# Last tile's tail reworked: layer sums gathered without identity matmuls, final activations split between ScalarE and VectorE

A Trainium2 kernel in raw Bass, reviewed for correctness before it was run.

## The reference

~~~python
import numpy as np
import jax
import jax.numpy as jnp
def _softmax(x, axis=-1):
    return jax.nn.softmax(x, axis=axis)
def _gelu(x):
    return jax.nn.gelu(x, approximate=True)
def _silu(x):
    return jax.nn.silu(x)
def _sigmoid(x):
    return jax.nn.sigmoid(x)
def _layernorm(x, axis=-1, eps=1e-05):
    m = jnp.mean(x, axis=axis, keepdims=True)
    v = jnp.var(x, axis=axis, keepdims=True)
    return (x - m) / jnp.sqrt(v + eps)
def _scatter_add(tgt, idx, src, axis=0):
    return tgt.at[idx].add(src)
def _segment_sum(src, seg, n):
    return jax.ops.segment_sum(src, seg, n)
kernel_name = 'mk_dlrm_tower_d1_rec_r8_8725f2'
def setup_inputs(seed: int=0):
    np.random.seed(seed)
    _w = jnp.asarray
    def _rec_inputs():
        import jax
        import jax.numpy as jnp
        _tk = jax.random.key(seed)
        dense_ctx = jax.random.normal(jax.random.fold_in(_tk, 190), (1024, 16), jnp.float32)
        ids = jnp.stack([jax.random.randint(jax.random.fold_in(_tk, 200 + f), (1024,), 0, v, jnp.int32) for f, v in enumerate([1250, 1000, 1000, 1000, 125000, 1250, 12500, 1000, 1000, 12500, 1000, 12500, 12500, 12500, 1000, 1250, 1000, 125000, 1250, 1000, 12500, 12500, 12500, 1250, 125000, 1000, 125000, 1000, 12500, 125000, 1250, 1000])], axis=1)
        tbl_0 = 0.05 * jax.random.normal(jax.random.fold_in(_tk, 500 + 0), (1250, 16), jnp.float32)
        tbl_1 = 0.05 * jax.random.normal(jax.random.fold_in(_tk, 500 + 1), (1000, 16), jnp.float32)
        tbl_2 = 0.05 * jax.random.normal(jax.random.fold_in(_tk, 500 + 2), (1000, 16), jnp.float32)
        tbl_3 = 0.05 * jax.random.normal(jax.random.fold_in(_tk, 500 + 3), (1000, 16), jnp.float32)
        tbl_4 = 0.05 * jax.random.normal(jax.random.fold_in(_tk, 500 + 4), (125000, 16), jnp.float32)
        tbl_5 = 0.05 * jax.random.normal(jax.random.fold_in(_tk, 500 + 5), (1250, 16), jnp.float32)
        tbl_6 = 0.05 * jax.random.normal(jax.random.fold_in(_tk, 500 + 6), (12500, 16), jnp.float32)
        tbl_7 = 0.05 * jax.random.normal(jax.random.fold_in(_tk, 500 + 7), (1000, 16), jnp.float32)
        tbl_8 = 0.05 * jax.random.normal(jax.random.fold_in(_tk, 500 + 8), (1000, 16), jnp.float32)
        tbl_9 = 0.05 * jax.random.normal(jax.random.fold_in(_tk, 500 + 9), (12500, 16), jnp.float32)
        tbl_10 = 0.05 * jax.random.normal(jax.random.fold_in(_tk, 500 + 10), (1000, 16), jnp.float32)
        tbl_11 = 0.05 * jax.random.normal(jax.random.fold_in(_tk, 500 + 11), (12500, 16), jnp.float32)
        tbl_12 = 0.05 * jax.random.normal(jax.random.fold_in(_tk, 500 + 12), (12500, 16), jnp.float32)
        tbl_13 = 0.05 * jax.random.normal(jax.random.fold_in(_tk, 500 + 13), (12500, 16), jnp.float32)
        tbl_14 = 0.05 * jax.random.normal(jax.random.fold_in(_tk, 500 + 14), (1000, 16), jnp.float32)
        tbl_15 = 0.05 * jax.random.normal(jax.random.fold_in(_tk, 500 + 15), (1250, 16), jnp.float32)
        tbl_16 = 0.05 * jax.random.normal(jax.random.fold_in(_tk, 500 + 16), (1000, 16), jnp.float32)
        tbl_17 = 0.05 * jax.random.normal(jax.random.fold_in(_tk, 500 + 17), (125000, 16), jnp.float32)
        tbl_18 = 0.05 * jax.random.normal(jax.random.fold_in(_tk, 500 + 18), (1250, 16), jnp.float32)
        tbl_19 = 0.05 * jax.random.normal(jax.random.fold_in(_tk, 500 + 19), (1000, 16), jnp.float32)
        tbl_20 = 0.05 * jax.random.normal(jax.random.fold_in(_tk, 500 + 20), (12500, 16), jnp.float32)
        tbl_21 = 0.05 * jax.random.normal(jax.random.fold_in(_tk, 500 + 21), (12500, 16), jnp.float32)
        tbl_22 = 0.05 * jax.random.normal(jax.random.fold_in(_tk, 500 + 22), (12500, 16), jnp.float32)
        tbl_23 = 0.05 * jax.random.normal(jax.random.fold_in(_tk, 500 + 23), (1250, 16), jnp.float32)
        tbl_24 = 0.05 * jax.random.normal(jax.random.fold_in(_tk, 500 + 24), (125000, 16), jnp.float32)
        tbl_25 = 0.05 * jax.random.normal(jax.random.fold_in(_tk, 500 + 25), (1000, 16), jnp.float32)
        tbl_26 = 0.05 * jax.random.normal(jax.random.fold_in(_tk, 500 + 26), (125000, 16), jnp.float32)
        tbl_27 = 0.05 * jax.random.normal(jax.random.fold_in(_tk, 500 + 27), (1000, 16), jnp.float32)
        tbl_28 = 0.05 * jax.random.normal(jax.random.fold_in(_tk, 500 + 28), (12500, 16), jnp.float32)
        tbl_29 = 0.05 * jax.random.normal(jax.random.fold_in(_tk, 500 + 29), (125000, 16), jnp.float32)
        tbl_30 = 0.05 * jax.random.normal(jax.random.fold_in(_tk, 500 + 30), (1250, 16), jnp.float32)
        tbl_31 = 0.05 * jax.random.normal(jax.random.fold_in(_tk, 500 + 31), (1000, 16), jnp.float32)
        _rk = jax.random.fold_in(_tk, 7)
        W_top1 = 0.0693375 * jax.random.normal(jax.random.fold_in(_tk, 801), (208, 512), jnp.float32)
        W_top2 = 0.0441942 * jax.random.normal(jax.random.fold_in(_tk, 802), (512, 256), jnp.float32)
        W_top3 = 0.0625 * jax.random.normal(jax.random.fold_in(_tk, 803), (256, 1), jnp.float32)
        b_top1 = jnp.zeros((512,), jnp.float32)
        b_top2 = jnp.zeros((256,), jnp.float32)
        return (dense_ctx, ids, tbl_0, tbl_1, tbl_2, tbl_3, tbl_4, tbl_5, tbl_6, tbl_7, tbl_8, tbl_9, tbl_10, tbl_11, tbl_12, tbl_13, tbl_14, tbl_15, tbl_16, tbl_17, tbl_18, tbl_19, tbl_20, tbl_21, tbl_22, tbl_23, tbl_24, tbl_25, tbl_26, tbl_27, tbl_28, tbl_29, tbl_30, tbl_31, W_top1, b_top1, W_top2, b_top2, W_top3)
    dense_ctx, ids, tbl_0, tbl_1, tbl_2, tbl_3, tbl_4, tbl_5, tbl_6, tbl_7, tbl_8, tbl_9, tbl_10, tbl_11, tbl_12, tbl_13, tbl_14, tbl_15, tbl_16, tbl_17, tbl_18, tbl_19, tbl_20, tbl_21, tbl_22, tbl_23, tbl_24, tbl_25, tbl_26, tbl_27, tbl_28, tbl_29, tbl_30, tbl_31, W_top1, b_top1, W_top2, b_top2, W_top3 = _rec_inputs()
    def _L0_rec_setup():
        import jax, jax.numpy as jnp
        import numpy as np
        B, M, D = (2048, 32, 16)
        LAYERS = [64, 64, 64]
        key = jax.random.key(seed)
        ks = jax.random.split(key, 4)
        inp = {'embeddings': jax.random.normal(ks[0], (B, M, D), dtype=jnp.float32)}
        hk_1 = M
        for i, hk in enumerate(LAYERS):
            scale = (2.0 / (M * hk_1 + hk)) ** 0.5
            inp[f'W{i}'] = jax.random.normal(ks[i + 1], (M, hk_1, hk), dtype=jnp.float32) * scale
            hk_1 = hk
        return inp
    _L0_rec_all = _L0_rec_setup()
    _L0_rec_in = {k: v for k, v in _L0_rec_all.items() if k in ('W0', 'W1', 'W2')}
    del _L0_rec_all
    return {'dense_ctx': dense_ctx, 'ids': ids, 'tbl_0': tbl_0, 'tbl_1': tbl_1, 'tbl_2': tbl_2, 'tbl_3': tbl_3, 'tbl_4': tbl_4, 'tbl_5': tbl_5, 'tbl_6': tbl_6, 'tbl_7': tbl_7, 'tbl_8': tbl_8, 'tbl_9': tbl_9, 'tbl_10': tbl_10, 'tbl_11': tbl_11, 'tbl_12': tbl_12, 'tbl_13': tbl_13, 'tbl_14': tbl_14, 'tbl_15': tbl_15, 'tbl_16': tbl_16, 'tbl_17': tbl_17, 'tbl_18': tbl_18, 'tbl_19': tbl_19, 'tbl_20': tbl_20, 'tbl_21': tbl_21, 'tbl_22': tbl_22, 'tbl_23': tbl_23, 'tbl_24': tbl_24, 'tbl_25': tbl_25, 'tbl_26': tbl_26, 'tbl_27': tbl_27, 'tbl_28': tbl_28, 'tbl_29': tbl_29, 'tbl_30': tbl_30, 'tbl_31': tbl_31, 'W_top1': W_top1, 'b_top1': b_top1, 'W_top2': W_top2, 'b_top2': b_top2, 'W_top3': W_top3, 'L0_rec_W0': _L0_rec_in['W0'], 'L0_rec_W1': _L0_rec_in['W1'], 'L0_rec_W2': _L0_rec_in['W2']}
def reference(dense_ctx, ids, tbl_0, tbl_1, tbl_2, tbl_3, tbl_4, tbl_5, tbl_6, tbl_7, tbl_8, tbl_9, tbl_10, tbl_11, tbl_12, tbl_13, tbl_14, tbl_15, tbl_16, tbl_17, tbl_18, tbl_19, tbl_20, tbl_21, tbl_22, tbl_23, tbl_24, tbl_25, tbl_26, tbl_27, tbl_28, tbl_29, tbl_30, tbl_31, W_top1, b_top1, W_top2, b_top2, W_top3, L0_rec_W0, L0_rec_W1, L0_rec_W2):
    import jax
    import jax.numpy as jnp
    def _L0_rec_ref(embeddings, W0, W1, W2):
        import jax, jax.numpy as jnp
        import numpy as np
        B, M, D = (2048, 32, 16)
        LAYERS = [64, 64, 64]
        x0 = embeddings
        xk = x0
        outs = []
        for W in (W0, W1, W2):
            xk = jax.nn.relu(jnp.einsum('bmd,bhd,mhk->bkd', x0, xk, W))
            outs.append(jnp.sum(xk, axis=2))
        return jnp.concatenate(outs, axis=1)
    e = jnp.stack([tbl_0[ids[:, 0]], tbl_1[ids[:, 1]], tbl_2[ids[:, 2]], tbl_3[ids[:, 3]], tbl_4[ids[:, 4]], tbl_5[ids[:, 5]], tbl_6[ids[:, 6]], tbl_7[ids[:, 7]], tbl_8[ids[:, 8]], tbl_9[ids[:, 9]], tbl_10[ids[:, 10]], tbl_11[ids[:, 11]], tbl_12[ids[:, 12]], tbl_13[ids[:, 13]], tbl_14[ids[:, 14]], tbl_15[ids[:, 15]], tbl_16[ids[:, 16]], tbl_17[ids[:, 17]], tbl_18[ids[:, 18]], tbl_19[ids[:, 19]], tbl_20[ids[:, 20]], tbl_21[ids[:, 21]], tbl_22[ids[:, 22]], tbl_23[ids[:, 23]], tbl_24[ids[:, 24]], tbl_25[ids[:, 25]], tbl_26[ids[:, 26]], tbl_27[ids[:, 27]], tbl_28[ids[:, 28]], tbl_29[ids[:, 29]], tbl_30[ids[:, 30]], tbl_31[ids[:, 31]]], axis=1)
    z = _L0_rec_ref(e, L0_rec_W0, L0_rec_W1, L0_rec_W2)
    z = z.reshape(z.shape[0], -1)
    h = jnp.concatenate([z, dense_ctx], axis=1)
    h = jnp.maximum(h @ W_top1 + b_top1, 0.0)
    h = jnp.maximum(h @ W_top2 + b_top2, 0.0)
    y = h @ W_top3
    return y
_drawn_inputs = setup_inputs
def setup_inputs(seed=0):
    import zlib
    import numpy as np
    out = dict(_drawn_inputs(seed))
    spreads = {'b_top1': (0.0, 2.0), 'b_top2': (0.0, 0.8)}
    factors = {'tbl_0': 8.0,
     'tbl_1': 8.0,
     'tbl_2': 8.0,
     'tbl_3': 8.0,
     'tbl_4': 8.0,
     'tbl_5': 8.0,
     'tbl_6': 8.0,
     'tbl_7': 8.0,
     'tbl_8': 8.0,
     'tbl_9': 8.0,
     'tbl_10': 8.0,
     'tbl_11': 8.0,
     'tbl_12': 8.0,
     'tbl_13': 8.0,
     'tbl_14': 8.0,
     'tbl_15': 8.0,
     'tbl_16': 8.0,
     'tbl_17': 8.0,
     'tbl_18': 8.0,
     'tbl_19': 8.0,
     'tbl_20': 8.0,
     'tbl_21': 8.0,
     'tbl_22': 8.0,
     'tbl_23': 8.0,
     'tbl_24': 8.0,
     'tbl_25': 8.0,
     'tbl_26': 8.0,
     'tbl_27': 8.0,
     'tbl_28': 8.0,
     'tbl_29': 8.0,
     'tbl_30': 8.0,
     'tbl_31': 8.0,
     'L0_rec_W0': 3.611,
     'L0_rec_W1': 8.0,
     'L0_rec_W2': 8.0,
     'dense_ctx': 7.51}
    for name, (base, spread) in spreads.items():
        noise = np.random.default_rng([zlib.crc32(name.encode()), seed]).standard_normal(out[name].shape)
        drawn = base * np.exp(spread * noise) if base else spread * noise
        out[name] = jnp.asarray(drawn.astype(out[name].dtype))
    for name, factor in factors.items():
        out[name] = (out[name] * factor).astype(out[name].dtype)
    return out
~~~

## The kernel before

This version passed the check below.

~~~python
from contextlib import ExitStack
import numpy as np
import concourse.bass as bass
from concourse import mybir
F32 = mybir.dt.float32
I32 = mybir.dt.int32
U32 = mybir.dt.uint32
ALU = mybir.AluOpType
ACT = mybir.ActivationFunctionType
AX_X = mybir.AxisListType.X
P = 128
FIELDS = 32
DIM = 16
BATCH = 1024
MAPS = 64
SAMPLES = 64
COLS = SAMPLES * DIM
HALF = 512
SH = SAMPLES // 2
STREAMS = BATCH // SAMPLES
TB = 2 * SAMPLES
TILES = BATCH // TB
GROUPS = P // FIELDS
GATHERS = SAMPLES // GROUPS
ROWS = 2 * FIELDS
NCH = FIELDS * MAPS // P
BASES = [1, 5, 9, 13, 0, 2, 3, 4, 6, 7, 8, 10, 11, 12, 14, 15]
L0CH = 4
H1, H2 = 512, 256
DENSE = 16
ZD_ROWS = MAPS + DENSE
Y_ROW = 96
ZSUM_COPIES = 6
ZD_BUFS = 3
ZG_BUFS = 4
DMA_RING = 8192
CHUNKS = {(0, 0): [(4, 0)], (0, 1): [(4, 0), (10, 2)], (0, 2): [(12, 4)],
          (1, 0): [(4, 0)], (1, 1): [(14, 2)], (1, 2): [(4, 1), (9, 2)]}
CHUNKS_AT = {(0, 1): [(14, 2)], (0, 2): [(6, 1), (8, 1)], (STREAMS - 1, 2): [(12, 4)]}
ORDER = [(0, 0, 0), (0, 1, 0), (1, 0, 0), (0, 2, 0), (1, 1, 0), (0, 2, 1)]
for _t in range(1, TILES):
    ORDER += [(2 * _t - 1, 2, 0), (2 * _t, 0, 0), (2 * _t - 1, 2, 1), (2 * _t, 1, 0), (2 * _t + 1, 0, 0),
              (2 * _t, 1, 1), (2 * _t + 1, 1, 0), (2 * _t, 2, 0)]
ORDER += [(STREAMS - 1, 2, 0)]
SUMS_AFTER = {0: 5, 1: 5, 2: 4}
GATHERS_FIRST = 24
GATHERS_EARLY = 8
GATHERS_AFTER = {(0, 1, 1): [3, 3], (1, 1, 0): [3, 3], (0, 2, 0): [3, 3, 2, 2], (1, 2, 0): [3], (1, 2, 1): [3, 4]}
GATHERS_AFTER_AT = {(0, 1, 0): [4, 7], (0, 2, 0): [3], (1, 1, 0): [3, 4], (0, 2, 1): [7],
                    (STREAMS - 1, 2, 0): [0, 0, 0, 0]}
GATHERS_MORE = {(2 * t, 1, 1): 3 for t in range(1, 6)}
def chunks(stream, layer):
    return CHUNKS_AT.get((stream, layer), CHUNKS[stream % 2, layer])
class Plan:
    def __init__(self):
        self.dve, self.pool, self.merged = [], [], []
        nd = ng = 0
        for stream, layer, part in ORDER:
            parts = chunks(stream, layer)
            first = sum(map(sum, parts[:part]))
            split = first + parts[part][0]
            n = split + parts[part][1]
            step = 1 if (stream, layer) == (0, 0) else 2
            dve = [("dve", nd + i, j, min(step, split - j)) for i, j in enumerate(range(first, split, step))]
            pool = [("pool", ng + i, j, 1) for i, j in enumerate(range(split, n))]
            merged, taken = [], 0
            for i, item in enumerate(dve):
                merged.append(item)
                while taken < len(pool) and (taken + 1) * len(dve) <= (i + 1) * (len(pool) + 1):
                    merged.append(pool[taken])
                    taken += 1
            self.dve.append(dve)
            self.pool.append(pool)
            self.merged.append(merged + pool[taken:])
            nd += len(dve)
            ng += len(pool)
PLAN = Plan()
def last_part(q):
    stream, layer, part = ORDER[q]
    return part == len(chunks(stream, layer)) - 1
def end_of(stream, layer):
    return ORDER.index((stream, layer, len(chunks(stream, layer)) - 1))
def by_act(stream, layer):
    if stream < 2:
        return layer == 2
    return (layer > 0 or stream % 2 == 1) and (stream, layer) != (STREAMS - 1, 2)
def sums_to(stream, layer):
    return sum(last_part(q) and not by_act(*ORDER[q][:2]) for q in range(end_of(stream, layer) + 1))
def act_sums_to(stream, layer):
    return sum(last_part(q) and by_act(*ORDER[q][:2]) for q in range(end_of(stream, layer) + 1))
def phase_before(stream, layer):
    if layer > 0:
        return stream, layer - 1
    return (stream - 2, 2) if stream > 1 else None
def sums_at():
    items = [(q, x) for q in range(len(ORDER)) for x in range(len(PLAN.dve[q]))]
    at = {}
    for q, (stream, layer, _) in enumerate(ORDER):
        if last_part(q) and not by_act(stream, layer):
            i = items.index((q, len(PLAN.dve[q]) - 1)) + SUMS_AFTER[layer]
            at[q] = items[i] if i < len(items) else None
    return at
def evacuations(stream, layer):
    return sum(last_part(q) and ORDER[q][1] < 2 for q in range(end_of(stream, layer) + 1))
def build_cin_tower(nc, ids, dense_t, tables, w0a, w0b, w12, wtop1, btop1, wtop2, btop2, wtop3, eye, out):
    with ExitStack() as ctx:
        def sb(name, shape, dt=F32):
            return ctx.enter_context(nc.sbuf_tensor(name, shape, dt))
        def psum(name, shape):
            return ctx.enter_context(nc.psum_tensor(name, shape, F32))
        def sem(name):
            return ctx.enter_context(nc.semaphore(name))
        rolled = sb("rolled", [P, 2, NCH, COLS])
        zd = sb("zd", [P, ZD_BUFS, 2, COLS])
        zg = sb("zg", [P, ZG_BUFS, COLS])
        xk_sb = sb("xk_sb", [P, 2, COLS])
        base = sb("base", [P, COLS])
        relu_ab = sb("relu_ab", [P, 2, HALF])
        emb = sb("emb", [P, 2, GATHERS * DIM])
        ids_sb = sb("ids_sb", [P, 1 + STREAMS * GATHERS], I32)
        index = sb("index", [P, STREAMS * GATHERS], I32)
        w0 = sb("w0", [P, L0CH + 1, MAPS])
        w12_sb = sb("w12_sb", [P, 2, NCH, MAPS])
        wt1a = sb("wt1a", [P, H1])
        wt1b = sb("wt1b", [ZD_ROWS, H1])
        wt2 = sb("wt2", [P, H1 // P, H2])
        wt3 = sb("wt3", [P, H2 // P])
        bt1 = sb("bt1", [P, H1 // P])
        bt2 = sb("bt2", [P, H2 // P])
        eye_sb = sb("eye_sb", [P, P])
        zpart = sb("zpart", [P, 2, 3, 2, SH])
        z01 = sb("z01", [P, TB])
        z2d_y = sb("z2d_y", [P, BATCH])
        h1 = sb("h1", [P, H1 // P, TB])
        h2 = sb("h2", [P, H2 // P, TB])
        z2d, y_sb = z2d_y[0:ZD_ROWS, :], z2d_y[Y_ROW:Y_ROW + 1, :]
        w0rev = zg[:, 0, 0:L0CH * MAPS].rearrange("p (j k) -> p j k", k=MAPS)
        acc = psum("acc", [P, 3, HALF])
        xk_ps = psum("xk_ps", [P, 2, COLS])
        stage = acc[:, 2, :]
        mlp = psum("mlp", [P, HALF])
        y_bank = mlp[0:1, 2 * TB:3 * TB]
        scratch = nc.dram_tensor("x0_scratch", [STREAMS, ROWS, COLS], F32, kind="Internal").ap()
        first_ids_in = sem("first_ids_in")
        later_ids_in = sem("later_ids_in")
        first_index = sem("first_index")
        later_index = sem("later_index")
        w0_in = sem("w0_in")
        w0_ready = sem("w0_ready")
        const_in = sem("const_in")
        const_count = 16 * 10
        gathered = [sem("gathered_a"), sem("gathered_b")]
        scratch_in = [sem("scratch_a_in"), sem("scratch_b_in")]
        base_in = sem("base_in")
        rolled_in = [[sem(f"rolled_{'ab'[s]}{j}_in") for j in range(NCH)] for s in range(2)]
        base_ps = sem("base_ps")
        squares_ready = sem("squares_ready")
        zd_ready = sem("zd_ready")
        zd_used = sem("zd_used")
        zg_ready = sem("zg_ready")
        zg_used = sem("zg_used")
        xk_ps_ready = sem("xk_ps_ready")
        xk_sb_ready = sem("xk_sb_ready")
        relu_ready = sem("relu_ready")
        reduced = sem("reduced")
        summed = sem("summed")
        zsum_sb = sem("zsum_sb")
        h1_done = sem("h1_done")
        h1_sb = sem("h1_sb")
        h2_done = sem("h2_done")
        h2_sb = sem("h2_sb")
        y_done = sem("y_done")
        y_ready = sem("y_ready")
        last_z01_done = sem("last_z01_done")
        last_z01_sb = sem("last_z01_sb")
        last_z2_done = sem("last_z2_done")
        last_z2_sb = sem("last_z2_sb")
        last_h1_done = sem("last_h1_done")
        last_h1_sb = sem("last_h1_sb")
        last_h2_done = sem("last_h2_done")
        last_h2_sb = sem("last_h2_sb")
        out_done = sem("out_done")
        block = ctx.enter_context(nc.Block())
        def repeated(x, w):
            return bass.AP(x.tensor, x.offset, [x.ap[0], [0, w], x.ap[-1]])
        def bank_of(stream, layer):
            return 2 if layer == 0 else stream % 2
        def by_half(x):
            return x.rearrange("p (s h b) -> p s h b", s=2, h=2)
        last_h1_bank = [xk_ps[:, 0, 0:TB], xk_ps[:, 0, HALF:HALF + TB], stage[:, 0:TB], acc[:, 0, 0:TB]]
        last_h2_bank = [mlp[:, 0:TB], acc[:, 1, 0:TB]]
        last_y_bank = xk_ps[0:1, 0, 0:TB]
        @block.sync
        def _(sp):
            def store_scratch(i):
                sp.wait_ge(gathered[i % 2], 16 * GATHERS * (i // 2 + 1))
                for copy in range(2):
                    sp.dma_start(scratch[i, copy * FIELDS:(copy + 1) * FIELDS, :].rearrange(
                        "f (g c) -> (f g) c", g=GROUPS), emb[:, i % 2, :]).then_inc(scratch_in[i % 2], 16)
            def rows_from(first, i, step):
                return bass.AP(scratch.tensor, scratch.offset + (i * ROWS + first) * COLS,
                               [[COLS, FIELDS], [step * COLS, GROUPS], [1, COLS]])
            def load_stream(i):
                s = i % 2
                sp.wait_ge(scratch_in[s], 32 * (i // 2 + 1))
                if i > 0:
                    if i == 1:
                        sp.wait_ge(zd_ready, len(PLAN.dve[0]))
                    else:
                        sp.wait_ge(base_ps, 2 * (i - 1))
                    sp.wait_ge(squares_ready, i)
                sp.dma_start(base[:, :], rows_from(0, i, 0)).then_inc(base_in, 16)
                user = (i - 2, 2) if i > 1 else (i, 1)
                items = [x for q in range(len(ORDER)) if ORDER[q][:2] == user for x in PLAN.merged[q]]
                for who, n, first, w in sorted(items, key=lambda item: item[2] >= L0CH):
                    if i > 1:
                        sp.wait_ge(zd_ready if who == "dve" else zg_ready, n + 1)
                    for j in range(first, first + w):
                        sp.dma_start(rolled[:, s, j, :], rows_from(BASES[j], i, 1)).then_inc(rolled_in[s][j], 16)
            sp.dma_start(ids_sb[:, 0:1 + GATHERS], ids[:, 0:1 + GATHERS]).then_inc(first_ids_in, 16)
            sp.dma_start(ids_sb[:, 1 + GATHERS:], ids[:, 1 + GATHERS:]).then_inc(later_ids_in, 16)
            sp.dma_start(w0[:, :, :], w0a).then_inc(w0_in, 16)
            sp.dma_start(w0rev, w0b).then_inc(w0_in, 16)
            sp.dma_start(w12_sb[:, 0, :, :], w12[0]).then_inc(const_in, 16)
            sp.dma_start(w12_sb[:, 1, :, :], w12[1]).then_inc(const_in, 16)
            sp.dma_start(eye_sb[:, :], eye).then_inc(const_in, 16)
            sp.dma_start(wt1a[:, :], wtop1[0:P, :]).then_inc(const_in, 16)
            sp.dma_start(wt1b[:, :], wtop1[P:P + ZD_ROWS, :]).then_inc(const_in, 16)
            sp.dma_start(wt2[:, :, :], wtop2.rearrange("(c p) n -> p c n", p=P)).then_inc(const_in, 16)
            sp.dma_start(wt3[:, :], wtop3).then_inc(const_in, 16)
            sp.dma_start(bt1[:, :], btop1).then_inc(const_in, 16)
            sp.dma_start(bt2[:, :], btop2).then_inc(const_in, 16)
            sp.dma_start(z2d[MAPS:ZD_ROWS, :], dense_t).then_inc(const_in, 16)
            for i in range(STREAMS):
                store_scratch(i)
                load_stream(i)
            sp.wait_ge(y_ready, TILES)
            sp.dma_start(out.rearrange("b o -> o b"), y_sb[:, :]).then_inc(out_done, 16)
            sp.wait_ge(out_done, 16)
        @block.gpsimd
        def _(pool):
            def gather(g):
                i, c = g // GATHERS, g % GATHERS
                if c == 0:
                    if i == 1:
                        pool.wait_ge(later_index, 1)
                    if i > 1:
                        pool.wait_ge(scratch_in[i % 2], 32 * (i // 2))
                pool.indirect_dma_start(emb[:, i % 2, c * DIM:(c + 1) * DIM], None, tables,
                                        bass.IndirectOffsetOnAxis(index[:, g:g + 1].bitcast(U32), 0)
                                        ).then_inc(gathered[i % 2], 16)
            def product(q, n, j):
                stream, layer, _ = ORDER[q]
                s = stream % 2
                if n >= ZG_BUFS:
                    pool.wait_ge(zg_used, n - ZG_BUFS + 1)
                if layer == 1:
                    pool.wait_ge(rolled_in[s][j], 16 * (stream // 2 + 1))
                nc.gpsimd.tensor_tensor(zg[:, n % ZG_BUFS, :], rolled[:, s, j, :], xk_sb[:, s, :],
                                        ALU.mult).then_inc(zg_ready, 1)
            total = STREAMS * GATHERS
            pool.wait_ge(first_index, 1)
            done = 0
            def gathers(n):
                nonlocal done
                for g in range(done, min(total, done + n)):
                    gather(g)
                    done = g + 1
            gathers(GATHERS_FIRST)
            pool.wait_ge(zd_ready, len(PLAN.dve[0]))
            gathers(GATHERS_EARLY)
            for q, (stream, layer, part) in enumerate(ORDER):
                if PLAN.pool[q]:
                    pool.wait_ge(xk_sb_ready, 4 * evacuations(*phase_before(stream, layer)))
                for x, (_, n, j, _) in enumerate(PLAN.pool[q]):
                    product(q, n, j)
                    gathers(GATHERS_AFTER_AT.get(ORDER[q], GATHERS_AFTER.get((stream % 2, layer, part)))[x])
                gathers(GATHERS_MORE.get(ORDER[q], 0))
        @block.vector
        def _(dve):
            dve.wait_ge(first_ids_in, 16)
            nc.vector.tensor_tensor(index[:, 0:GATHERS], ids_sb[:, 1:1 + GATHERS],
                                    ids_sb[:, 0:1].to_broadcast([P, GATHERS]), ALU.add).then_inc(first_index, 1)
            dve.wait_ge(later_ids_in, 16)
            nc.vector.tensor_tensor(index[:, GATHERS:], ids_sb[:, 1 + GATHERS:],
                                    ids_sb[:, 0:1].to_broadcast([P, (STREAMS - 1) * GATHERS]),
                                    ALU.add).then_inc(later_index, 1)
            dve.wait_ge(w0_in, 32)
            nc.vector.tensor_tensor(w0[:, 0:L0CH, :], w0[:, 0:L0CH, :], w0rev,
                                    ALU.add).then_inc(w0_ready, 1)
            def reduce_d(q):
                stream, layer, _ = ORDER[q]
                s, t = stream % 2, stream // 2
                if layer == 0 and s == 0 and t > 1:
                    dve.wait_ge(zsum_sb, ZSUM_COPIES * (t - 1))
                dve.wait_ge(relu_ready, sums_to(stream, layer))
                nc.vector.tensor_reduce(zpart[:, t % 2, layer, s, :],
                                        relu_ab[:, s, :].rearrange("p (b d) -> p b d", d=DIM),
                                        AX_X, ALU.add).then_inc(reduced, 1)
            sums = sums_at()
            for q, (stream, layer, _) in enumerate(ORDER):
                s = stream % 2
                if q == 0:
                    dve.wait_ge(base_in, 16)
                elif layer == 0:
                    dve.wait_ge(base_ps, 2 * stream)
                else:
                    dve.wait_ge(xk_ps_ready, 4 * evacuations(*phase_before(stream, layer)))
                for x, (_, n, j, w) in enumerate(PLAN.dve[q]):
                    if n >= ZD_BUFS:
                        dve.wait_ge(zd_used, n - ZD_BUFS + 1)
                    for c in range(j, j + w):
                        if layer == 0 or (layer == 1 and c >= L0CH):
                            dve.wait_ge(rolled_in[s][c], 16 * (stream // 2 + 1))
                    layer_in = base[:, :] if q == 0 else xk_ps[:, s, :]
                    nc.vector.tensor_tensor(zd[:, n % ZD_BUFS, 0:w, :], rolled[:, s, j:j + w, :],
                                            repeated(layer_in, w), ALU.mult).then_inc(zd_ready, 1)
                    for r in sums:
                        if sums[r] == (q, x):
                            reduce_d(r)
                if q == 0:
                    dve.wait_ge(zd_used, len(PLAN.dve[0]))
                    for copy in range(2):
                        nc.vector.tensor_scalar_max(xk_ps[copy * MAPS:(copy + 1) * MAPS, s, HALF:],
                                                    acc[MAPS:P, bank_of(0, 0), :], 0.0).then_inc(xk_ps_ready, 1)
            for r in sums:
                if sums[r] is None:
                    reduce_d(r)
        @block.scalar
        def _(act):
            def base_to_ps(i):
                s = i % 2
                if i > 1:
                    act.wait_ge(zd_ready, PLAN.dve[end_of(i - 2, 2)][-1][1] + 1)
                act.wait_ge(base_in, 16 * (i + 1))
                for h in range(2):
                    nc.scalar.copy(xk_ps[:, s, h * HALF:(h + 1) * HALF],
                                   base[:, h * HALF:(h + 1) * HALF]).then_inc(base_ps, 1)
            def squares(i):
                nc.scalar.activation(xk_sb[:, i % 2, :], base[:, :], ACT.Square).then_inc(squares_ready, 1)
            def wait_end(stream, layer):
                who, n, _, _ = PLAN.merged[end_of(stream, layer)][-1]
                act.wait_ge(zd_used if who == "dve" else zg_used, n + 1)
            def sum_d(stream, layer):
                s, t, bank = stream % 2, stream // 2, bank_of(stream, layer)
                before = phase_before(stream, layer)
                if by_act(*before):
                    act.wait_ge(summed, act_sums_to(*before))
                else:
                    act.wait_ge(reduced, sums_to(*before))
                if t > 1:
                    act.wait_ge(zsum_sb, ZSUM_COPIES * (t - 1))
                for b in range(SH):
                    cols = slice(b * DIM, (b + 1) * DIM)
                    end = nc.scalar.activation(relu_ab[:, s, cols], acc[:, bank, cols], ACT.Relu,
                                               accum_out=zpart[:, t % 2, layer, s, b:b + 1])
                end.then_inc(summed, 1)
            def evacuate(stream, layer):
                s, bank = stream % 2, bank_of(stream, layer)
                wait_end(stream, layer)
                if layer < 2:
                    copies = [(xk_ps, xk_ps_ready), (xk_sb, xk_sb_ready)]
                    if (s, layer) != (0, 0):
                        copies.reverse()
                    for dst, ready in copies:
                        for h in range(2):
                            if (stream, layer, h) == (0, 0, 1):
                                if dst is xk_ps:
                                    continue
                                act.wait_ge(xk_ps_ready, 4)
                            for copy in range(2):
                                nc.scalar.activation(
                                    dst[copy * MAPS:(copy + 1) * MAPS, s, h * HALF:(h + 1) * HALF],
                                    acc[h * MAPS:(h + 1) * MAPS, bank, :], ACT.Relu).then_inc(ready, 1)
                if by_act(stream, layer):
                    return
                before = phase_before(stream, layer)
                if before and by_act(*before):
                    act.wait_ge(summed, act_sums_to(*before))
                elif before:
                    act.wait_ge(reduced, sums_to(*before))
                nc.scalar.activation(relu_ab[:, s, :], acc[:, bank, :], ACT.Relu).then_inc(relu_ready, 1)
            def zsum_to_sb(m):
                act.wait_ge(reduced, sums_to(2 * m + 1, 1))
                act.wait_ge(summed, act_sums_to(2 * m + 1, 2))
                if m > 0:
                    act.wait_ge(h1_done, m)
                for layer, dst in enumerate([z01[0:MAPS, :], z01[MAPS:P, :], z2d[0:MAPS, m * TB:(m + 1) * TB]]):
                    for h in range(2):
                        nc.scalar.copy(by_half(dst)[:, :, h, :],
                                       zpart[h * MAPS:(h + 1) * MAPS, m % 2, layer, :, :]).then_inc(zsum_sb, 1)
            def h1_to_sb(m):
                act.wait_ge(h1_done, m + 1)
                for c in range(H1 // P):
                    nc.scalar.activation(h1[:, c, :], mlp[:, c * TB:(c + 1) * TB], ACT.Relu,
                                         bias=bt1[:, c:c + 1]).then_inc(h1_sb, 1)
            def h2_to_sb(m):
                act.wait_ge(h2_done, m + 1)
                for c in range(H2 // P):
                    nc.scalar.activation(h2[:, c, :], mlp[:, c * TB:(c + 1) * TB], ACT.Relu,
                                         bias=bt2[:, c:c + 1]).then_inc(h2_sb, 1)
            def y_to_sb(m):
                act.wait_ge(y_done, m + 1)
                nc.scalar.copy(y_sb[:, m * TB:(m + 1) * TB], y_bank).then_inc(y_ready, 1)
            act.wait_ge(base_in, 16)
            squares(0)
            evacuate(0, 0)
            base_to_ps(1)
            squares(1)
            evacuate(0, 1)
            evacuate(1, 0)
            evacuate(1, 1)
            act.wait_ge(const_in, const_count)
            for t in range(1, TILES):
                a, b, m = 2 * t, 2 * t + 1, t - 1
                base_to_ps(a)
                wait_end(a - 2, 2)
                squares(a)
                sum_d(a - 2, 2)
                evacuate(a, 0)
                base_to_ps(b)
                wait_end(b - 2, 2)
                squares(b)
                sum_d(b - 2, 2)
                if m > 0:
                    h2_to_sb(m - 1)
                evacuate(b, 0)
                zsum_to_sb(m)
                if m > 0:
                    y_to_sb(m - 1)
                sum_d(b, 0)
                evacuate(a, 1)
                h1_to_sb(m)
                sum_d(a, 1)
                evacuate(b, 1)
                sum_d(b, 1)
            wait_end(STREAMS - 2, 2)
            sum_d(STREAMS - 2, 2)
            h2_to_sb(TILES - 2)
            y_to_sb(TILES - 2)
            evacuate(STREAMS - 1, 2)
            act.wait_ge(last_z01_done, 1)
            nc.scalar.copy(z01[:, :], stage[:, 0:TB]).then_inc(last_z01_sb, 1)
            m = TILES - 1
            act.wait_ge(last_z2_done, 1)
            nc.scalar.copy(z2d[0:MAPS, m * TB:], mlp[0:MAPS, TB:2 * TB]).then_inc(last_z2_sb, 1)
            for c in range(H1 // P):
                act.wait_ge(last_h1_done, c + 1)
                nc.scalar.activation(h1[:, c, :], last_h1_bank[c], ACT.Relu, bias=bt1[:, c:c + 1]
                                     ).then_inc(last_h1_sb, 1)
            for c in range(H2 // P):
                act.wait_ge(last_h2_done, c + 1)
                nc.scalar.activation(h2[:, c, :], last_h2_bank[c], ACT.Relu, bias=bt2[:, c:c + 1]
                                     ).then_inc(last_h2_sb, 1)
            act.wait_ge(y_done, TILES)
            nc.scalar.copy(y_sb[:, m * TB:], last_y_bank).then_inc(y_ready, 1)
        @block.tensor
        def _(pe):
            def phase(q, between={}):
                stream, layer, part = ORDER[q]
                s, bank, merged = stream % 2, bank_of(stream, layer), PLAN.merged[q]
                if layer == 0 and stream > 0 and by_act(stream - 1, 0):
                    pe.wait_ge(summed, act_sums_to(stream - 1, 0))
                elif layer == 0 and stream > 0:
                    pe.wait_ge(relu_ready, sums_to(stream - 1, 0))
                elif layer == 1 and part == 0 and stream > 1:
                    pe.wait_ge(summed, act_sums_to(stream - 2, 2))
                elif layer == 2 and part == 0 and by_act(stream, 1):
                    pe.wait_ge(summed, act_sums_to(stream, 1))
                elif layer == 2 and part == 0:
                    pe.wait_ge(relu_ready, sums_to(stream, 1))
                for i, (who, n, j, w) in enumerate(merged):
                    pe.wait_ge(zd_ready if who == "dve" else zg_ready, n + 1)
                    for c in range(w):
                        weights = w0[:, j + c, :] if layer == 0 else w12_sb[:, layer - 1, j + c, :]
                        z = zd[:, n % ZD_BUFS, c, :] if who == "dve" else zg[:, n % ZG_BUFS, :]
                        for h in range(2):
                            end = nc.tensor.matmul(acc[h * MAPS:(h + 1) * MAPS, bank, :], weights,
                                                   z[:, h * HALF:(h + 1) * HALF],
                                                   start=(j + c == 0),
                                                   stop=(i == len(merged) - 1 and c == w - 1
                                                         and last_part(q)))
                    end.then_inc(zd_used if who == "dve" else zg_used, 1)
                    if layer == 0 and i == 0:
                        pe.wait_ge(squares_ready, stream + 1)
                        for h in range(2):
                            nc.tensor.matmul(acc[h * MAPS:(h + 1) * MAPS, bank, :], w0[:, L0CH, :],
                                             xk_sb[:, s, h * HALF:(h + 1) * HALF], start=False, stop=False)
                    if i in between:
                        between[i]()
            def half_sums(m, dst, layer):
                for h in range(2):
                    end = nc.tensor.matmul(by_half(dst)[:, :, h, :], eye_sb[:, h * MAPS:(h + 1) * MAPS],
                                           zpart[:, m % 2, layer, :, :], start=True, stop=True)
                return end
            def mlp1(m):
                pe.wait_ge(zsum_sb, ZSUM_COPIES * (m + 1))
                if m > 0:
                    pe.wait_ge(y_ready, m)
                for c in range(H1 // P):
                    dst = mlp[:, c * TB:(c + 1) * TB]
                    nc.tensor.matmul(dst, wt1a[:, c * P:(c + 1) * P], z01[:, :], start=True, stop=False)
                    end = nc.tensor.matmul(dst, wt1b[:, c * P:(c + 1) * P], z2d[:, m * TB:(m + 1) * TB],
                                           start=False, stop=True)
                end.then_inc(h1_done, 1)
            def mlp2(m):
                pe.wait_ge(h1_sb, 4 * (m + 1))
                for c in range(H2 // P):
                    for k in range(H1 // P):
                        end = nc.tensor.matmul(mlp[:, c * TB:(c + 1) * TB], wt2[:, k, c * P:(c + 1) * P],
                                               h1[:, k, :], start=(k == 0), stop=(k == H1 // P - 1))
                end.then_inc(h2_done, 1)
            def mlp3(m):
                pe.wait_ge(h2_sb, 2 * (m + 1))
                for k in range(H2 // P):
                    end = nc.tensor.matmul(y_bank, wt3[:, k:k + 1], h2[:, k, :],
                                           start=(k == 0), stop=(k == H2 // P - 1))
                end.then_inc(y_done, 1)
            pe.wait_ge(w0_ready, 1)
            pe.wait_ge(const_in, const_count)
            def last_sums():
                pe.wait_ge(reduced, sums_to(STREAMS - 1, 0))
                pe.wait_ge(summed, act_sums_to(STREAMS - 1, 1))
                half_sums(TILES - 1, stage[0:MAPS, 0:TB], 0)
                half_sums(TILES - 1, stage[MAPS:P, 0:TB], 1).then_inc(last_z01_done, 1)
            for q in range(6):
                phase(q)
            for m in range(TILES - 1):
                q = 6 + 8 * m
                for x in range(3):
                    phase(q + x)
                phase(q + 3, {1: lambda: mlp2(m - 1)} if m > 0 else {})
                phase(q + 4)
                phase(q + 5, {4: lambda: mlp3(m - 1)} if m > 0 else {})
                phase(q + 6, {3: lambda: mlp1(m)})
                phase(q + 7)
            m = TILES - 2
            phase(len(ORDER) - 1, {1: lambda: mlp2(m), 4: lambda: mlp3(m), 6: last_sums})
            m = TILES - 1
            pe.wait_ge(last_z01_sb, 1)
            pe.wait_ge(summed, act_sums_to(STREAMS - 2, 2))
            for c in range(H1 // P):
                nc.tensor.matmul(last_h1_bank[c], wt1a[:, c * P:(c + 1) * P], z01[:, :], start=True, stop=False)
            pe.wait_ge(y_ready, m)
            pe.wait_ge(reduced, sums_to(STREAMS - 1, 2))
            half_sums(m, mlp[0:MAPS, TB:2 * TB], 2).then_inc(last_z2_done, 1)
            pe.wait_ge(last_z2_sb, 1)
            for c in range(H1 // P):
                nc.tensor.matmul(last_h1_bank[c], wt1b[:, c * P:(c + 1) * P], z2d[:, m * TB:],
                                 start=False, stop=True).then_inc(last_h1_done, 1)
            for k in range(H1 // P):
                pe.wait_ge(last_h1_sb, k + 1)
                for c in range(H2 // P):
                    end = nc.tensor.matmul(last_h2_bank[c], wt2[:, k, c * P:(c + 1) * P], h1[:, k, :],
                                           start=(k == 0), stop=(k == H1 // P - 1))
                    if k == H1 // P - 1:
                        end.then_inc(last_h2_done, 1)
            for k in range(H2 // P):
                pe.wait_ge(last_h2_sb, k + 1)
                end = nc.tensor.matmul(last_y_bank, wt3[:, k:k + 1], h2[:, k, :],
                                       start=(k == 0), stop=(k == H2 // P - 1))
            end.then_inc(y_done, 1)
def layout(inputs):
    p = np.arange(P)
    base = np.array(BASES)
    m = (base[:, None] + p[None, :] % 4 + p[None, :] // 4) % FIELDS
    h = np.broadcast_to(p % MAPS, m.shape)
    w12 = np.stack([np.asarray(inputs[f"L0_rec_W{n}"])[m, h].transpose(1, 0, 2) for n in (1, 2)])
    W0 = np.asarray(inputs["L0_rec_W0"])
    h0 = np.broadcast_to(p // 4, m.shape)
    w0a = np.zeros((P, L0CH + 1, MAPS), np.float32)
    w0a[:, 0:L0CH] = W0[m, h0].transpose(1, 0, 2)[:, 0:L0CH]
    w0a[0:P:4, L0CH] = W0[np.arange(FIELDS), np.arange(FIELDS)]
    w0b = np.array(W0[h0, m].transpose(1, 0, 2)[:, 0:L0CH])
    w0b[3:P:4, L0CH - 1] = 0.0
    tables = [np.asarray(inputs[f"tbl_{f}"]) for f in range(FIELDS)]
    first = np.concatenate([[0], np.cumsum([len(x) for x in tables])[:-1]]).astype(np.int32)
    ids = np.asarray(inputs["ids"]).reshape(STREAMS, GROUPS, GATHERS, FIELDS).transpose(3, 1, 0, 2)
    ids = np.concatenate([np.repeat(first, GROUPS)[:, None], ids.reshape(P, STREAMS * GATHERS)], axis=1)
    return {
        "ids": ids.astype(np.int32),
        "dense_t": np.asarray(inputs["dense_ctx"]).T,
        "tables": np.concatenate(tables),
        "w0a": w0a, "w0b": w0b, "w12": w12,
        "wtop1": np.asarray(inputs["W_top1"]), "btop1": np.asarray(inputs["b_top1"]).reshape(-1, P).T,
        "wtop2": np.asarray(inputs["W_top2"]), "btop2": np.asarray(inputs["b_top2"]).reshape(-1, P).T,
        "wtop3": np.asarray(inputs["W_top3"]).reshape(-1, P).T,
        "eye": np.eye(P, dtype=np.float32),
    }
def kernel(**inputs):
    from concourse import bacc
    from concourse.bass_utils import run_bass_kernel_spmd
    arrays = {f"{k}_in": np.ascontiguousarray(v) for k, v in layout(inputs).items()}
    nc = bacc.Bacc("TRN2", target_bir_lowering=False, num_devices=1,
                   dynamic_dma_scratch_size=DMA_RING)
    aps = {k[:-3]: nc.dram_tensor(k, v.shape, mybir.dt.from_np(v.dtype), kind="ExternalInput").ap()
           for k, v in arrays.items()}
    out = nc.dram_tensor("y_out", (BATCH, 1), F32, kind="ExternalOutput").ap()
    build_cin_tower(nc, out=out, **aps)
    r = run_bass_kernel_spmd(nc, [arrays], core_ids=[0])
    return r.results[0]["y_out"]
~~~

## The change

The change shortens the serial tail after the last stream. The last tile's layer sums no longer pass through identity matmuls and PSUM. ScalarE copies the finished parts of `zpart` straight into `z01` and `z2d`, and VectorE reduces the last stream's layer 2 directly into its place in `z2d`. The `eye` input and its semaphores go away, and the second half of the last h2 activation moves to VectorE so that both halves can run side by side.

~~~diff
--- before.py
+++ after.py
@@ -101,9 +101,9 @@
             at[q] = items[i] if i < len(items) else None
     return at
 def evacuations(stream, layer):
     return sum(last_part(q) and ORDER[q][1] < 2 for q in range(end_of(stream, layer) + 1))
-def build_cin_tower(nc, ids, dense_t, tables, w0a, w0b, w12, wtop1, btop1, wtop2, btop2, wtop3, eye, out):
+def build_cin_tower(nc, ids, dense_t, tables, w0a, w0b, w12, wtop1, btop1, wtop2, btop2, wtop3, out):
     with ExitStack() as ctx:
         def sb(name, shape, dt=F32):
             return ctx.enter_context(nc.sbuf_tensor(name, shape, dt))
         def psum(name, shape):
@@ -126,9 +126,8 @@
         wt2 = sb("wt2", [P, H1 // P, H2])
         wt3 = sb("wt3", [P, H2 // P])
         bt1 = sb("bt1", [P, H1 // P])
         bt2 = sb("bt2", [P, H2 // P])
-        eye_sb = sb("eye_sb", [P, P])
         zpart = sb("zpart", [P, 2, 3, 2, SH])
         z01 = sb("z01", [P, TB])
         z2d_y = sb("z2d_y", [P, BATCH])
         h1 = sb("h1", [P, H1 // P, TB])
@@ -147,9 +146,9 @@
         later_index = sem("later_index")
         w0_in = sem("w0_in")
         w0_ready = sem("w0_ready")
         const_in = sem("const_in")
-        const_count = 16 * 10
+        const_count = 16 * 9
         gathered = [sem("gathered_a"), sem("gathered_b")]
         scratch_in = [sem("scratch_a_in"), sem("scratch_b_in")]
         base_in = sem("base_in")
         rolled_in = [[sem(f"rolled_{'ab'[s]}{j}_in") for j in range(NCH)] for s in range(2)]
@@ -170,16 +169,14 @@
         h2_done = sem("h2_done")
         h2_sb = sem("h2_sb")
         y_done = sem("y_done")
         y_ready = sem("y_ready")
-        last_z01_done = sem("last_z01_done")
-        last_z01_sb = sem("last_z01_sb")
-        last_z2_done = sem("last_z2_done")
+        last_z_sb = sem("last_z_sb")
         last_z2_sb = sem("last_z2_sb")
         last_h1_done = sem("last_h1_done")
         last_h1_sb = sem("last_h1_sb")
         last_h2_done = sem("last_h2_done")
-        last_h2_sb = sem("last_h2_sb")
+        last_h2_sb = [sem(f"last_h2_{c}_sb") for c in range(H2 // P)]
         out_done = sem("out_done")
         block = ctx.enter_context(nc.Block())
         def repeated(x, w):
             return bass.AP(x.tensor, x.offset, [x.ap[0], [0, w], x.ap[-1]])
@@ -222,9 +219,8 @@
             sp.dma_start(w0[:, :, :], w0a).then_inc(w0_in, 16)
             sp.dma_start(w0rev, w0b).then_inc(w0_in, 16)
             sp.dma_start(w12_sb[:, 0, :, :], w12[0]).then_inc(const_in, 16)
             sp.dma_start(w12_sb[:, 1, :, :], w12[1]).then_inc(const_in, 16)
-            sp.dma_start(eye_sb[:, :], eye).then_inc(const_in, 16)
             sp.dma_start(wt1a[:, :], wtop1[0:P, :]).then_inc(const_in, 16)
             sp.dma_start(wt1b[:, :], wtop1[P:P + ZD_ROWS, :]).then_inc(const_in, 16)
             sp.dma_start(wt2[:, :, :], wtop2.rearrange("(c p) n -> p c n", p=P)).then_inc(const_in, 16)
             sp.dma_start(wt3[:, :], wtop3).then_inc(const_in, 16)
@@ -293,8 +289,16 @@
                 s, t = stream % 2, stream // 2
                 if layer == 0 and s == 0 and t > 1:
                     dve.wait_ge(zsum_sb, ZSUM_COPIES * (t - 1))
                 dve.wait_ge(relu_ready, sums_to(stream, layer))
+                if (stream, layer) == (STREAMS - 1, 2):
+                    place = by_half(z2d[0:MAPS, t * TB:(t + 1) * TB])
+                    for h in range(2):
+                        nc.vector.tensor_reduce(place[:, s, h, :],
+                                                relu_ab[h * MAPS:(h + 1) * MAPS, s, :].rearrange(
+                                                    "p (b d) -> p b d", d=DIM),
+                                                AX_X, ALU.add).then_inc(last_z2_sb, 1)
+                    return
                 nc.vector.tensor_reduce(zpart[:, t % 2, layer, s, :],
                                         relu_ab[:, s, :].rearrange("p (b d) -> p b d", d=DIM),
                                         AX_X, ALU.add).then_inc(reduced, 1)
             sums = sums_at()
@@ -325,8 +329,11 @@
                                                     acc[MAPS:P, bank_of(0, 0), :], 0.0).then_inc(xk_ps_ready, 1)
             for r in sums:
                 if sums[r] is None:
                     reduce_d(r)
+            dve.wait_ge(last_h2_done, 2)
+            nc.vector.tensor_scalar(h2[:, 1, 0:TB], last_h2_bank[1], bt2[:, 1:2], 0.0, ALU.add, ALU.max
+                                    ).then_inc(last_h2_sb[1], 1)
         @block.scalar
         def _(act):
             def base_to_ps(i):
                 s = i % 2
@@ -437,22 +444,25 @@
             wait_end(STREAMS - 2, 2)
             sum_d(STREAMS - 2, 2)
             h2_to_sb(TILES - 2)
             y_to_sb(TILES - 2)
+            act.wait_ge(reduced, sums_to(STREAMS - 1, 1))
+            m = TILES - 1
+            for layer, dst in enumerate([z01[0:MAPS, 0:TB], z01[MAPS:P, 0:TB]]):
+                for h in range(2):
+                    nc.scalar.copy(by_half(dst)[:, :, h, :],
+                                   zpart[h * MAPS:(h + 1) * MAPS, m % 2, layer, :, :]).then_inc(last_z_sb, 1)
+            for h in range(2):
+                nc.scalar.copy(by_half(z2d[0:MAPS, m * TB:])[:, 0, h, :],
+                               zpart[h * MAPS:(h + 1) * MAPS, m % 2, 2, 0, :]).then_inc(last_z_sb, 1)
             evacuate(STREAMS - 1, 2)
-            act.wait_ge(last_z01_done, 1)
-            nc.scalar.copy(z01[:, :], stage[:, 0:TB]).then_inc(last_z01_sb, 1)
-            m = TILES - 1
-            act.wait_ge(last_z2_done, 1)
-            nc.scalar.copy(z2d[0:MAPS, m * TB:], mlp[0:MAPS, TB:2 * TB]).then_inc(last_z2_sb, 1)
             for c in range(H1 // P):
                 act.wait_ge(last_h1_done, c + 1)
                 nc.scalar.activation(h1[:, c, :], last_h1_bank[c], ACT.Relu, bias=bt1[:, c:c + 1]
                                      ).then_inc(last_h1_sb, 1)
-            for c in range(H2 // P):
-                act.wait_ge(last_h2_done, c + 1)
-                nc.scalar.activation(h2[:, c, :], last_h2_bank[c], ACT.Relu, bias=bt2[:, c:c + 1]
-                                     ).then_inc(last_h2_sb, 1)
+            act.wait_ge(last_h2_done, 1)
+            nc.scalar.activation(h2[:, 0, 0:TB], last_h2_bank[0], ACT.Relu, bias=bt2[:, 0:1]
+                                 ).then_inc(last_h2_sb[0], 1)
             act.wait_ge(y_done, TILES)
             nc.scalar.copy(y_sb[:, m * TB:], last_y_bank).then_inc(y_ready, 1)
         @block.tensor
         def _(pe):
@@ -487,13 +497,8 @@
                             nc.tensor.matmul(acc[h * MAPS:(h + 1) * MAPS, bank, :], w0[:, L0CH, :],
                                              xk_sb[:, s, h * HALF:(h + 1) * HALF], start=False, stop=False)
                     if i in between:
                         between[i]()
-            def half_sums(m, dst, layer):
-                for h in range(2):
-                    end = nc.tensor.matmul(by_half(dst)[:, :, h, :], eye_sb[:, h * MAPS:(h + 1) * MAPS],
-                                           zpart[:, m % 2, layer, :, :], start=True, stop=True)
-                return end
             def mlp1(m):
                 pe.wait_ge(zsum_sb, ZSUM_COPIES * (m + 1))
                 if m > 0:
                     pe.wait_ge(y_ready, m)
@@ -517,13 +522,8 @@
                                            start=(k == 0), stop=(k == H2 // P - 1))
                 end.then_inc(y_done, 1)
             pe.wait_ge(w0_ready, 1)
             pe.wait_ge(const_in, const_count)
-            def last_sums():
-                pe.wait_ge(reduced, sums_to(STREAMS - 1, 0))
-                pe.wait_ge(summed, act_sums_to(STREAMS - 1, 1))
-                half_sums(TILES - 1, stage[0:MAPS, 0:TB], 0)
-                half_sums(TILES - 1, stage[MAPS:P, 0:TB], 1).then_inc(last_z01_done, 1)
             for q in range(6):
                 phase(q)
             for m in range(TILES - 1):
                 q = 6 + 8 * m
@@ -534,30 +534,29 @@
                 phase(q + 5, {4: lambda: mlp3(m - 1)} if m > 0 else {})
                 phase(q + 6, {3: lambda: mlp1(m)})
                 phase(q + 7)
             m = TILES - 2
-            phase(len(ORDER) - 1, {1: lambda: mlp2(m), 4: lambda: mlp3(m), 6: last_sums})
+            phase(len(ORDER) - 1, {1: lambda: mlp2(m), 4: lambda: mlp3(m)})
             m = TILES - 1
-            pe.wait_ge(last_z01_sb, 1)
+            pe.wait_ge(last_z_sb, 6)
             pe.wait_ge(summed, act_sums_to(STREAMS - 2, 2))
             for c in range(H1 // P):
                 nc.tensor.matmul(last_h1_bank[c], wt1a[:, c * P:(c + 1) * P], z01[:, :], start=True, stop=False)
-            pe.wait_ge(y_ready, m)
-            pe.wait_ge(reduced, sums_to(STREAMS - 1, 2))
-            half_sums(m, mlp[0:MAPS, TB:2 * TB], 2).then_inc(last_z2_done, 1)
-            pe.wait_ge(last_z2_sb, 1)
+            pe.wait_ge(last_z2_sb, 2)
             for c in range(H1 // P):
                 nc.tensor.matmul(last_h1_bank[c], wt1b[:, c * P:(c + 1) * P], z2d[:, m * TB:],
                                  start=False, stop=True).then_inc(last_h1_done, 1)
+            pe.wait_ge(y_ready, m)
+            pe.wait_ge(relu_ready, sums_to(STREAMS - 1, 2))
             for k in range(H1 // P):
                 pe.wait_ge(last_h1_sb, k + 1)
                 for c in range(H2 // P):
                     end = nc.tensor.matmul(last_h2_bank[c], wt2[:, k, c * P:(c + 1) * P], h1[:, k, :],
                                            start=(k == 0), stop=(k == H1 // P - 1))
                     if k == H1 // P - 1:
                         end.then_inc(last_h2_done, 1)
             for k in range(H2 // P):
-                pe.wait_ge(last_h2_sb, k + 1)
+                pe.wait_ge(last_h2_sb[k], 1)
                 end = nc.tensor.matmul(last_y_bank, wt3[:, k:k + 1], h2[:, k, :],
                                        start=(k == 0), stop=(k == H2 // P - 1))
             end.then_inc(y_done, 1)
 def layout(inputs):
@@ -584,9 +583,8 @@
         "w0a": w0a, "w0b": w0b, "w12": w12,
         "wtop1": np.asarray(inputs["W_top1"]), "btop1": np.asarray(inputs["b_top1"]).reshape(-1, P).T,
         "wtop2": np.asarray(inputs["W_top2"]), "btop2": np.asarray(inputs["b_top2"]).reshape(-1, P).T,
         "wtop3": np.asarray(inputs["W_top3"]).reshape(-1, P).T,
-        "eye": np.eye(P, dtype=np.float32),
     }
 def kernel(**inputs):
     from concourse import bacc
     from concourse.bass_utils import run_bass_kernel_spmd
~~~

## The check

The check is the build for the chip, then a run in the instruction-level simulator with its race detector on. The run must end, and the outputs must be finite and agree with the reference within bounds. The ways it can end:

A. it passes
B. a data race: two accesses to the same memory (SBUF, PSUM or DRAM) that nothing orders, a PSUM bank conflict among them
C. a semaphore race: a wait that different increments can meet, or an increment or clear that is not ordered with a wait and can change what the wait sees
D. deadlock or hang: instructions wait on each other for ever, whether the build finds the cycle, the simulator stops, or the run times out
E. NaN or inf turns up in an output or on the way
F. wrong values: finite, but they differ from the reference by more than the check allows
G. a read of memory that was never written or still holds another tile's data, or an access out of bounds
H. the build refuses the kernel: no space, an operand or instruction that the hardware rules do not allow, or a check of the builder such as low-precision accumulation
I. the chip stops the program with an error

## The review, before the run

**Most doubtful: ScalarE reading `zpart` that ScalarE wrote.** `zsum_to_sb` waits on `summed` before such copies. The new copies wait only on `reduced`, so a same-engine read after write needs another chain.
- The `summed` counts are (15,0)=33, (14,1)=34, (15,1)=35 and (14,2)=36.
- Up to 35: `phase` of (15,2,0) makes PE wait `summed` ≥ 35 before its `mlp2(6)`. ScalarE's `h2_to_sb(6)` waits `h2_done` ≥ 7, so those sums are complete.
- For 36: `sum_d(STREAMS - 2, 2)` precedes `h2_to_sb(6)` on ScalarE. `mlp3(6)` waits `h2_sb` ≥ 14, and `y_to_sb(6)` waits `y_done` ≥ 7. ScalarE completes in order, which `end.then_inc(summed, 1)` already relies on. The copies come after that wait, so they are covered.
- (14,0) comes from VectorE. `sums_to(STREAMS - 1, 1)` is 4 + 7 = 11, exactly the remaining increments of `reduced`. No remaining wait asks for 12.

**Other buffers.**
- `z01` is rewritten after `mlp1(6)` read it; `h1_to_sb(6)` waited `h1_done` ≥ 7.
- `z2d` columns 896:960 come from ScalarE and 960:1024 from VectorE. They are disjoint, and PE waits `last_z_sb` ≥ 6 (4 + 2 increments) and `last_z2_sb` ≥ 2.
- `y_sb` sits on partition 96, clear of `z2d`. `zpart` layer 2, s=1 is no longer written for the last tile and no longer read.
- `relu_ab[:, 1]` is read by VectorE after `relu_ready` ≥ 12 (11 earlier increments plus (15,2)). Nothing overwrites it later.
- `h2[:, 1]` is written by VectorE after `last_h2_done` ≥ 2, which follows `mlp3(6)` on PE. The old reader and the old ScalarE writer are therefore both behind it.
- `bt2` on VectorE: VectorE never waits `const_in`, but PE did before any `last_h2_done`.
- `const_count` is 16 * 9: two `w12`, `wt1a`, `wt1b`, `wt2`, `wt3`, `bt1`, `bt2` and dense make nine.

**PSUM banks.**
- `last_h1_bank` uses two `xk_ps` banks, `stage` and `acc` bank 0. Slot 0 of `xk_ps` was last read for (14,2), and PE consumed all those products.
- `stage` was released by `summed` ≥ 35 and `acc` bank 0 by `summed` ≥ 36.
- `mlp` is overwritten after `y_ready` ≥ 7, and nothing between touches it now that the half sums are gone.
- `acc` bank 1 is overwritten after `relu_ready` ≥ 12, when ScalarE has finished reading it.
- In the h2 step ScalarE reads `mlp` and VectorE reads `acc` bank 1, while PE writes only `last_y_bank` in `xk_ps`. The Trainium skill's PSUM page forbids different engines on one bank and quadrant at once; no pair meets here. The h1 reads of that `xk_ps` bank precede `last_h2_sb[0]`.
- The wt1a matmuls use `start=True` and wt1b `start=False`, with no other group in those banks between them.

**Deadlock.** ScalarE's copies need only `mlp2(6)`, `mlp3(6)` and an early reduction. PE reaches both inside the last phase without needing those copies. Then the order is evacuate(15,2), VectorE's reduction, wt1b, h1, h2 on two engines, and y. There is no cycle. VectorE's final wait follows its own reduction.

**Layout.** Sample = s*64 + h*32 + b. `place[:, s, h, :]` takes `relu_ab` rows h*64 onward, summed over d, giving [64, 32]. This matches `zsum_to_sb`. Bias then max with 0 equals the Relu it replaces.

**Operands.** The h=1 reduction reads partitions 64–127 and writes 0–63. The passing version already shifts this way in `tensor_scalar_max` on VectorE and in ScalarE copies. It has one tensor input, so the two-input quadrant hazard does not arise. `tensor_scalar` mixes a [P, 1] pointer and an immediate, with one PSUM tensor input. No reference to `eye` or to a removed semaphore remains.

The least trusted place is the missing `summed` wait before the new copies, closed only through `h2_sb` and `y_done`.

Chances: A 0.87, B 0.05, C 0.01, D 0.01, E 0.01, F 0.01, G 0.01, H 0.02, I 0.01.

Forecast: A

## The result

The version passed the check. It also gave the right result on a Trainium2 chip.

## Why

**ScalarE's copies out of `zpart`.** They read sums that ScalarE wrote through `accum_out`, yet the new block waits only on `act.wait_ge(reduced, sums_to(STREAMS - 1, 1))`. That wait asks for 11 and covers the VectorE part, (14,0).

`summed` reaches 36: 2 from streams 0 and 1, 14 from the later even streams, 20 from the later odd ones. The 36th is (14,2). `sum_d(STREAMS - 2, 2)` precedes `h2_to_sb(TILES - 2)`, whose increments feed PE's `pe.wait_ge(h2_sb, 2 * (m + 1))` in `mlp3`. Then `y_to_sb` waits for `y_done` ≥ 7, and the copies follow. Given in-order ScalarE completion, the sums are finished.

Moving the copies up to directly behind `sum_d` would remove that chain for (14,2). The Trainium skill's page on VectorE perf modes reports stale reads when a ScalarE accumulator output feeds the next operation's `scale` with no semaphore between.

**Two writers of `z2d`, and `z01`.** For the last tile ScalarE writes columns 896:960 and VectorE 960:1024. PE waits for both: `pe.wait_ge(last_z_sb, 6)` matches 4 copies into `z01` and 2 into `z2d`, and `pe.wait_ge(last_z2_sb, 2)` matches VectorE's two reductions. A count of 4 in the first wait would have left ScalarE's `z2d` half unordered by that wait. `z01` is free because `h1_to_sb` had waited for `h1_done` ≥ 7.

**Two writers of `h2`.** ScalarE fills chunk 0 and VectorE chunk 1. Each has its own semaphore, `pe.wait_ge(last_h2_sb[k], 1)`. Had the old single `last_h2_sb` stayed with `k + 1`, VectorE's increment could have met the first wait while chunk 0 was unwritten. VectorE's `dve.wait_ge(last_h2_done, 2)` also places its write behind `mlp3(6)`, the old reader of `h2`.

**PSUM.** After the first `last_h2_done`, ScalarE may read `mlp` while PE still writes `acc` bank 1. VectorE reads `acc` bank 1 only after the second increment. PE may then write `last_y_bank`, which lies in `xk_ps`. These are different banks at each step.

Before PE overwrites `acc` bank 1, `last_z2_sb` ≥ 2 already implies that `relu_ready` reached 12, since VectorE's reduction waited for it. The explicit `relu_ready` wait repeats that order.

**Progress.** In code order PE runs `mlp2(6)` and `mlp3(6)` inside the last phase, before its wait on `last_z_sb`. ScalarE's copies need those, work of earlier phases such as the end of (14,2), and an early reduction, so neither engine waits on a later step of the other.

**Values.** `place[:, s, h, :]` takes rows `h * MAPS` onward, the same mapping as `zsum_to_sb`. `ALU.add` of `bt2[:, 1:2]` followed by `ALU.max` with 0.0 equals the Relu with bias.

**Not settled.** The pass does not show whether the race detector credits the `h2_sb`–`y_done` chain or accepts ScalarE's own order. The slips named above were not run, and no timing is shown.

## On a chip

This version also gave the right result on a Trainium2 chip, so the operand shifts and bank use held there; one result does not show that every timing is safe. Two engines overlapping in one PSUM bank and quadrant, which the check counts as a conflict, raise an error on the chip and can return wrong data, as the Trainium skill's PSUM page says.

## The review in hindsight

The forecast was right. The deciding step was closing the missing `summed` wait: counting (14,2) as the 36th increment and following it through `h2_sb` and `y_done` to the copies, with in-order completion on ScalarE as a stated assumption, instead of trusting program order alone.

There are two real flaws. "PE writes only `last_y_bank` in `xk_ps`" is too narrow: ScalarE starts at `last_h2_done` ≥ 1, when PE can still be writing `acc` bank 1. It is harmless because ScalarE reads `mlp`, another bank.

The review also never says why `last_h2_sb` became a list. With two engines producing the halves, that split is what keeps `pe.wait_ge(last_h2_sb[k], 1)` tied to the right half, so it deserved its own line.

## What to carry to other kernels

When work that one engine did is divided between two, give each producer its own semaphore, or wait for the full total; a partial count on a shared one can be met by the wrong producer. When a wait before a same-engine read is dropped, find the chain through another engine that still proves the write complete, and count it. When matmuls or evacuations move, list again which engine holds which PSUM bank at each step.
